# A change to a kernel

A Trainium2 kernel in raw Bass. Each change is traced through the code before it is run; then its result is given, and at the end why.

## The inputs

From the reference program:

~~~python
kernel_name = 'mk_adaln_attn_ffn_d1_seqx_r8_5d1dbd'
~~~

The reference program's inputs, by name, type and shape:

~~~text
x: float32 [64, 32, 512]
itok_B_0_15: int32 [64]
itok_B_9_3973: int32 [64]
L0_cond_weights: float32 [16, 32, 32]
L0_attn_Wqkv: float32 [512, 384]
L0_attn_bqkv: float32 [384]
L0_attn_Wo: float32 [128, 512]
L0_attn_bo: float32 [512]
L0_cond2_conv_w: float32 [1, 1, 5]
L0_ffn_weight: float32 [512, 512]
L0_ffn_bias: float32 [512]
~~~

## The kernel

This version passes the check below. Parts that the changes do not touch are left out, as marked.

~~~python
from contextlib import ExitStack
import concourse.bass as bass
from concourse import mybir
ALU = mybir.AluOpType
ACT = mybir.ActivationFunctionType
AX = mybir.AxisListType
F32 = mybir.dt.float32
F32R = mybir.dt.float32r
BF16 = mybir.dt.bfloat16
I32 = mybir.dt.int32
U32 = mybir.dt.uint32
P = 128
SUB = 2
PART_ROWS = (0, 32, 64)
AHEAD = 5
BLOCK = 32
E4M3_MAX = 448.0
E4M3_EMAX = 8
ROUND_GAIN = float(2 ** 20)
ROUND_FLOOR = 1.5 * 2.0 ** -6 * ROUND_GAIN
EXP_MASK = 0x7F800000
MANTISSA = 1 << 23
AMAX_FLOOR = 2.0 ** (E4M3_EMAX - 126)
# ... lines 24 to 37 left out
):
    B, C, T = x.shape
    D = wo.shape[0]
    N = ffn_w.shape[0]
    TAPS = conv_w.shape[2]
    JB = P // C
    TILES = B * C // P
    UNITS = TILES // SUB
    TC = T // P
    NB = T // BLOCK
    TOK = SUB * P
    WBLOCKS = N // TOK
    STEPS = UNITS + WBLOCKS
    QSCALE = float(D) ** -0.5
# ... lines 52 to 55 left out
    with ExitStack() as ctx:
        def sb(name, shape, dt):
            return ctx.enter_context(nc.sbuf_tensor(name, shape, dt))
        def pb(name, shape, dt):
            return ctx.enter_context(nc.psum_tensor(name, shape, dt))
        def sem(name):
            return ctx.enter_context(nc.semaphore(name))
# ... lines 63 to 104 left out
        eg = sb("eg", [P, 2, SUB], F32)
# ... lines 106 to 109 left out
        prob_n = sb("prob_n", [P, SUB, C], F32)
        prob_t = sb("prob_t", [P, SUB, P], F32)
# ... lines 112 to 115 left out
        gate_den = sb("gate_den", [P, SUB], F32)
        gate = sb("gate", [P, SUB], F32)
        amax = sb("amax", [P, 2, SUB, NB], F32)
        amax_g = sb("amax_g", [P, SUB, NB], F32)
        amax_e = sb("amax_e", [P, SUB, NB], F32)
        scale = sb("scale", [P, 2, SUB, NB], F32)
        inv = sb("inv", [P, SUB, NB], F32)
        inv_g = sb("inv_g", [P, SUB, NB], F32)
# ... lines 124 to 134 left out
        ps_v = pb("ps_v", [P, TOK], F32)
# ... lines 136 to 140 left out
        ps_tr = pb("ps_tr", [P, TC, TOK], BF16)
# ... lines 142 to 148 left out
        bo_loaded = sem("bo_loaded")
        ffn_w_loaded = [sem(f"ffn_w_loaded{v}") for v in range(WBLOCKS)]
        bias_loaded = sem("bias_loaded")
        taps_loaded = sem("taps_loaded")
# ... lines 153 to 158 left out
        same_done = sem("same_done")
        prob_t_zeroed = sem("prob_t_zeroed")
        ident_done = sem("ident_done")
        ones_done = sem("ones_done")
# ... lines 163 to 183 left out
        ysum_done = sem("ysum_done")
        gate_exp_done = sem("gate_exp_done")
        ffn_done = sem("ffn_done")
        ffn_out_done = sem("ffn_out_done")
# ... lines 188 to 194 left out
        v_turned = sem("v_turned")
        v_copied = sem("v_copied")
        scores_done = sem("scores_done")
        negmax_done = sem("negmax_done")
        prob_inv_done = sem("prob_inv_done")
        prob_n_done = sem("prob_n_done")
        prob_t_done = sem("prob_t_done")
        pv_done = sem("pv_done")
        o_hi_done = sem("o_hi_done")
        o_lo_done = sem("o_lo_done")
        xb_done = sem("xb_done")
        conv_done = sem("conv_done")
        gate_den_done = sem("gate_den_done")
        gate_done = sem("gate_done")
        amax_g_done = sem("amax_g_done")
        inv_g_done = sem("inv_g_done")
        amax_done = sem("amax_done")
        amax_e_done = sem("amax_e_done")
        scale_done = sem("scale_done")
        inv_done = sem("inv_done")
        h_done = sem("h_done")
        h_mag_done = sem("h_mag_done")
        h_sum_done = sem("h_sum_done")
        h_round_done = sem("h_round_done")
        h_clip_done = sem("h_clip_done")
        xq_done = sem("xq_done")
        tr_done = sem("tr_done")
        xq_t_done = sem("xq_t_done")
        block = ctx.enter_context(nc.Block())
        def is_unit(u):
            return 0 <= u < UNITS
        def ffn_bank(u, t):
            return ps_ffn[:] if u < UNITS - 2 or t == 0 else \
                ps_mix[u - (UNITS - 2)][:].rearrange("p c k -> p (c k)")
        def dequantise(engine, v, t0=0, t1=SUB):
            engine.wait_ge(h_clip_done, SUB * v + t1)
            engine.wait_ge(scale_done, v + 1)
            if v >= 2:
                engine.wait_ge(tr_done, SUB * (v - 1))
            engine.tensor_tensor(
                xq[:, v % 2, t0:t1].rearrange("p t (n k) -> p (t n) k", k=BLOCK),
                h_clip[:, v % 2, t0:t1].rearrange("p t (n k) -> p (t n) k", k=BLOCK),
                scale[:, v % 2, t0:t1].rearrange("p t n -> p (t n)").unsqueeze(2)
                .to_broadcast([P, (t1 - t0) * NB, BLOCK]), ALU.mult) \
                .then_inc(xq_done, t1 - t0)
        def final_sum(engine, u, t):
            engine.wait_ge(ffn_out_done, SUB * u + t + 1)
            engine.wait_ge(x2_done, SUB * u + t + 1)
            if u >= 1:
                engine.wait_ge(stored[t], 16 * u)
            engine.tensor_tensor(result[:, t, :], ffn_out[:, t, :], x2[:, u % 3, t, :],
                                 ALU.add) \
                .then_inc(result_done if u < UNITS - 1 else last_result_done, 1)
        def gather_mix_w(queue, u, t):
            i = SUB * u + t
            for j in range(JB):
                b = i * JB + j
                k = queue.value_load(cond_row[0:1, b:b + 1], min_val=0,
                                     max_val=cond_w.shape[0] - 1)
                queue.dma_start(mix_w[C * j:C * (j + 1), u, t, C * j:C * (j + 1)],
                                cond_w[bass.ds(k, 1)].rearrange("k c d -> (k c) d")) \
                    .then_inc(mix_w_loaded[i], 16)
        @block.sync
        def _(sp):
            def load_x(u, t):
                nc.sync.dma_start(x_sb[:, u, t, :], x_v[SUB * u + t]).then_inc(x_loaded[u], 16)
            def store(u):
                for t in range(SUB):
                    if u < UNITS - 1:
                        sp.wait_ge(result_done, SUB * u + t + 1)
                    else:
                        sp.wait_ge(last_result_done, t + 1)
                    nc.sync.dma_start(out_v[SUB * u + t], result[:, t, :]) \
                        .then_inc(stored[t], 16)
# ... lines 269 to 274 left out
            gather_mix_w(nc.sync, 0, 0)
            for u in range(1, UNITS):
                nc.sync.dma_start(x_sb[:, u], x_v[SUB * u:SUB * (u + 1)].rearrange("i p t -> p i t")) \
                    .then_inc(x_loaded[u], 32)
                for t in range(SUB):
                    gather_mix_w(nc.sync, u, t)
                if u >= AHEAD:
                    store(u - AHEAD)
            for u in range(UNITS - AHEAD, UNITS):
                store(u)
            for t in range(SUB):
                sp.wait_ge(stored[t], 16 * UNITS)
        @block.gpsimd
        def _(pool):
# ... lines 289 to 297 left out
            nc.gpsimd.memset(bias_rows[:], 0.0).then_inc(bias_rows_zeroed, 1)
            nc.gpsimd.memset(prob_t[:], 0.0).then_inc(prob_t_zeroed, 1)
            nc.gpsimd.memset(ones[:], 1.0).then_inc(ones_done, 1)
            def residual(u):
                pool.wait_ge(x_loaded[u], 32)
                if u == 0:
                    pool.wait_ge(bo_loaded, 16)
                if u >= 2:
                    pool.wait_ge(x2_done, SUB * (u - 1))
                nc.gpsimd.tensor_tensor(xb[:, u % 2], x_sb[:, u],
                                        bo_row[:].to_broadcast([P, SUB, T]), ALU.add) \
                    .then_inc(xb_done, 1)
            def split_mix_lo(u, t):
                if u >= 2 and t == 0:
                    pool.wait_ge(v_done, u - 1)
                pool.wait_ge(mix_f_done, SUB * u + t + 1)
                tok = slice(t * P, (t + 1) * P)
                nc.gpsimd.tensor_tensor(xc_lo[:, u % 2, :, tok], mix_f[:, u % 2, :, tok],
                                        xc_hi[:, u % 2, :, tok].bitcast(F32), ALU.subtract) \
                    .then_inc(xc_lo_done, 1)
# ... lines 318 to 342 left out
        def _(pe):
            def mix(u):
                for t in range(SUB):
                    pe.wait_ge(x_loaded[u], 32)
                    pe.wait_ge(mix_w_loaded[SUB * u + t], 16 * JB)
                    if u >= 1:
                        pe.wait_ge(mix_f_done, SUB * (u - 1) + t + 1)
                    for c in range(TC):
                        mm = nc.tensor.matmul(ps_mix[t][:, c, :], x_sb[:, u, t, c * P:(c + 1) * P],
                                              mix_w[:, u, t, :], start=True, stop=True)
                    mm.then_inc(mix_done, 1)
            def passes(u):
                hi, lo = xc_hi[:, u % 2], xc_lo[:, u % 2]
                return [(a, b, c) for a, b in ((wqkv_hi, hi), (wqkv_lo, hi), (wqkv_hi, lo))
                        for c in range(TC)]
            def project_qk(u, which, first=0, last=3):
                if which == 0 and first == 0:
                    if u == 0:
                        pe.wait_ge(wqkv_hi_done, 1)
                        pe.wait_ge(wqkv_lo_done, 1)
                    else:
                        pe.wait_ge(k_copied, u)
                    pe.wait_ge(xc_hi_done, SUB * (u + 1))
                steps = passes(u)
                for n in range(first * TC, last * TC):
                    w, xt, c = steps[n]
                    if n == 2 * TC and which == 0:
                        pe.wait_ge(xc_lo_done, SUB * (u + 1))
                    mm = nc.tensor.matmul(ps_qk[:, which, :], w[:, c, which * D:(which + 1) * D],
                                          xt[:, c, :], start=(n == 0), stop=(n == len(steps) - 1))
                if which == 1:
                    mm.then_inc(qk_done, 1)
            def project_v(u):
                if u >= 1:
                    pe.wait_ge(v_copied, u)
                steps = passes(u)
                for n, (w, xt, c) in enumerate(steps):
                    mm = nc.tensor.matmul(ps_v[:], w[:, c, 2 * D:3 * D], xt[:, c, :],
                                          start=(n == 0), stop=(n == len(steps) - 1))
                mm.then_inc(v_done, 1)
            def turn_v(u):
                if u == 0:
                    pe.wait_ge(ident_done, 2)
                pe.wait_ge(v_t_copied, u + 1)
                for t in range(SUB):
                    tok = slice(t * P, (t + 1) * P)
                    mm = nc.tensor.transpose(ps_v[:, tok], v_t[:, tok], ident_f[:])
                mm.then_inc(v_turned, 1)
            def scores(u):
                pe.wait_ge(q_copied, u + 1)
                pe.wait_ge(k_copied, u + 1)
                if u >= 1:
                    pe.wait_ge(o_hi_done, u)
                    pe.wait_ge(o_lo_done, u)
                for t in range(SUB):
                    for j in range(JB):
                        tok = slice(t * P + j * C, t * P + (j + 1) * C)
                        mm = nc.tensor.matmul(ps_s[j * C:(j + 1) * C, t, :], q_t[:, u % 2, tok],
                                              k_t[:, u % 2, tok], start=True, stop=True)
                mm.then_inc(scores_done, 1)
            def attend(u):
                pe.wait_ge(v_copied, u + 1)
                pe.wait_ge(prob_t_done, JB * (u + 1))
                pe.wait_ge(exp_done, SUB * (u + 1))
                for t in range(SUB):
                    mm = nc.tensor.matmul(ps_o[:, t * P:(t + 1) * P], v_sb[:, u % 2, t, :],
                                          prob_t[:, t, :], start=True, stop=True)
                mm.then_inc(pv_done, 1)
            def project_out(u, t):
                if u == 0 and t == 0:
                    pe.wait_ge(wo_hi_done, 1)
                    pe.wait_ge(wo_lo_done, 1)
                if t == 0:
                    pe.wait_ge(o_hi_done, u + 1)
                    pe.wait_ge(o_lo_done, u + 1)
                if t == 0 and u > 0:
                    pe.wait_ge(gate_exp_done, SUB * u)
                if t > 0:
                    pe.wait_ge(x2_done, SUB * u + t)
                tok = slice(t * P, (t + 1) * P)
                for n, (o, w) in enumerate(((o_hi, wo_hi), (o_hi, wo_lo), (o_lo, wo_hi))):
                    mm = nc.tensor.matmul(ps_wo[:], o[:, tok], w[:], start=(n == 0), stop=(n == 2))
                mm.then_inc(wo_done, 1)
            def convolve(u):
                if u == 0:
                    pe.wait_ge(band_done, 1)
                pe.wait_ge(ysum_done, SUB * (u + 1))
                nc.tensor.matmul(ps_conv, band[:], ysum[:], start=True, stop=True) \
                    .then_inc(conv_done, 1)
            def transpose(v, t):
                if v == 0:
                    pe.wait_ge(ident_done, 1)
                pe.wait_ge(xq_done, SUB * v + t + 1)
                if v >= 1 and t == 0:
                    pe.wait_ge(xq_t_done, SUB * v)
                for c in range(TC):
                    mm = nc.tensor.transpose(ps_tr[:, c, t * P:(t + 1) * P],
                                             xq[:, v % 2, t, c * P:(c + 1) * P], ident[:])
                mm.then_inc(tr_done, 1)
            def ffn(u, t):
                if u == 0 and t == 0:
                    pe.wait_ge(bias_done, len(PART_ROWS))
                    pe.wait_ge(ones_done, 1)
                pe.wait_ge(xq_t_done, SUB * (WBLOCKS + u) + t + 1)
                bank = ffn_bank(u, t)
                if u >= UNITS - 2 and t > 0:
                    pe.wait_ge(mix_f_done, TILES)
                elif u == UNITS - 1:
                    pe.wait_ge(ffn_out_done, SUB * u - 1)
                elif u > 0 or t > 0:
                    pe.wait_ge(ffn_out_done, SUB * u + t)
                nc.tensor.matmul(bank, ones[:], bias_rows[:], start=True, stop=False)
                for c in range(TC):
                    mm = nc.tensor.matmul(bank, xq_t[:, u % 2, c, t * P:(t + 1) * P],
                                          wq_t[:, c, :], start=False, stop=(c == TC - 1))
                mm.then_inc(ffn_done, 1)
            mix(0)
            project_qk(0, 0)
            project_qk(0, 1)
            mix(1)
            scores(0)
            project_v(0)
            for s in range(STEPS):
                for t in range(SUB if s < STEPS - 1 else 0):
                    transpose(s, t)
                if is_unit(s + 1):
                    project_qk(s + 1, 0, 0, 2)
                if is_unit(s):
                    turn_v(s)
                if is_unit(s + 1):
                    project_qk(s + 1, 0, 2, 3)
                if is_unit(s):
                    attend(s)
                if s == STEPS - 1:
                    transpose(s, 0)
                if is_unit(s - 2):
                    ffn(s - 2, 0)
                if is_unit(s):
                    project_out(s, 0)
                if is_unit(s + 2):
                    mix(s + 2)
                if is_unit(s):
                    project_out(s, 1)
                if is_unit(s + 1):
                    project_qk(s + 1, 1)
                if s == STEPS - 1:
                    transpose(s, 1)
                if is_unit(s - 2):
                    ffn(s - 2, 1)
                if is_unit(s):
                    convolve(s)
                if is_unit(s + 1):
                    scores(s + 1)
                if is_unit(s + 1):
                    project_v(s + 1)
        @block.scalar
        def _(act):
            nc.scalar.dma_start(wqkv_f[:], wqkv.rearrange("(c p) f -> p c f", p=P)) \
                .then_inc(wqkv_loaded, 16)
# ... lines 502 to 505 left out
            def late_loads():
                nc.scalar.dma_start(bias_row[:], ffn_b.partition_broadcast(P)) \
                    .then_inc(bias_loaded, 16)
                nc.scalar.dma_start(bo_row[:, 0, :], bo.partition_broadcast(P)) \
                    .then_inc(bo_loaded, 16)
                nc.scalar.dma_start(wo_f[:], wo).then_inc(wo_loaded, 16)
                nc.scalar.dma_start(ffn_w_f[:, SUB:2 * SUB],
                                    ffn_w[TOK:2 * TOK].rearrange("(n p) t -> p n t", p=P)) \
                    .then_inc(ffn_w_loaded[1], 16)
            def split_weights():
                act.wait_ge(wqkv_loaded, 16)
                nc.scalar.activation(wqkv_hi[:], wqkv_f[:], ACT.Copy).then_inc(wqkv_hi_done, 1)
                act.wait_ge(bqkv_loaded, 16)
                nc.scalar.mul(bq_scaled[:], bqkv_sb[:, 0:1], QSCALE).then_inc(bq_done, 1)
            def split_wo():
                act.wait_ge(wo_loaded, 16)
                nc.scalar.activation(wo_hi[:], wo_f[:], ACT.Copy).then_inc(wo_hi_done, 1)
            def exp_scores(u):
                act.wait_ge(negmax_done, u + 1)
                if u >= 1:
                    act.wait_ge(prob_n_done, u)
                for t in range(SUB):
                    nc.scalar.activation(prob[:, t, :], ps_s[:, t, :], ACT.Exp,
                                         bias=negmax[:, t:t + 1],
                                         accum_out=psum_row[:, t:t + 1]).then_inc(exp_done, 1)
            def copy_mix(u):
                if u >= 2:
                    act.wait_ge(v_done, u - 1)
                    act.wait_ge(xc_lo_done, SUB * (u - 1))
                for t in range(SUB):
                    act.wait_ge(mix_done, SUB * u + t + 1)
                    tok = slice(t * P, (t + 1) * P)
                    nc.scalar.activation(xc_hi[:, u % 2, :, tok], ps_mix[t][:], ACT.Copy) \
                        .then_inc(xc_hi_done, 1)
                    nc.scalar.activation(mix_f[:, u % 2, :, tok], ps_mix[t][:], ACT.Copy) \
                        .then_inc(mix_f_done, 1)
            def magnitude(v):
                if v >= 2:
                    act.wait_ge(h_round_done, SUB * (v - 1))
                for t in range(SUB):
                    act.wait_ge(h_done, SUB * v + t + 1)
                    nc.scalar.activation(h_mag[:, v % 2, t, :], h[:, v % 2, t, :], ACT.Abs,
                                         scale=ROUND_GAIN).then_inc(h_mag_done, 1)
            def copy_o_hi(u):
                act.wait_ge(pv_done, u + 1)
                if u >= 1:
                    act.wait_ge(wo_done, SUB * u)
                nc.scalar.activation(o_hi[:], ps_o, ACT.Copy).then_inc(o_hi_done, 1)
            def copy_qk(u):
                act.wait_ge(qk_done, u + 1)
                if u == 0:
                    act.wait_ge(bq_done, 1)
                if u >= 2:
                    act.wait_ge(scores_done, u - 1)
                nc.scalar.activation(q_t[:, u % 2], ps_qk[:, 0, :], ACT.Identity,
                                     bias=bq_scaled[:], scale=QSCALE).then_inc(q_copied, 1)
                nc.scalar.activation(k_t[:, u % 2], ps_qk[:, 1, :], ACT.Identity,
                                     bias=bqkv_sb[:, 1:2]).then_inc(k_copied, 1)
            def copy_v_t(u):
                act.wait_ge(v_done, u + 1)
                if u >= 1:
                    act.wait_ge(v_turned, u)
                nc.scalar.activation(v_t[:], ps_v[:], ACT.Identity, bias=bqkv_sb[:, 2:3]) \
                    .then_inc(v_t_copied, 1)
            def copy_v(u):
                act.wait_ge(v_turned, u + 1)
                if u >= 2:
                    act.wait_ge(pv_done, u - 1)
                nc.scalar.activation(v_sb[:, u % 2], ps_v[:].rearrange("p (t d) -> p t d", t=SUB),
                                     ACT.Copy).then_inc(v_copied, 1)
            def exp_gate(u):
                act.wait_ge(conv_done, u + 1)
                if u == 0:
                    act.wait_ge(neg_len_done, 1)
                if u >= 2:
                    act.wait_ge(gate_den_done, u - 1)
                for t in range(SUB):
                    i = SUB * u + t
                    nc.scalar.activation(eg[:, u % 2, t:t + 1], ps_conv[:, t:t + 1], ACT.Exp,
                                         scale=neg_len_inv[:, i:i + 1]).then_inc(gate_exp_done, 1)
            def copy_transposed(v, t0=0, t1=SUB):
                act.wait_ge(tr_done, SUB * v + t1)
                if v >= WBLOCKS + 2:
                    act.wait_ge(ffn_done, SUB * (v - WBLOCKS - 1))
                dst = wq_t[:, :, v * TOK:(v + 1) * TOK] if v < WBLOCKS else xq_t[:, v % 2]
                cols = slice(t0 * P, t1 * P)
                nc.scalar.activation(dst[:, :, cols], ps_tr[:, :, cols], ACT.Copy) \
                    .then_inc(xq_t_done, t1 - t0)
            def copy_ffn(u, t):
                act.wait_ge(ffn_done, SUB * u + t + 1)
                if u >= 1:
                    act.wait_ge(result_done, SUB * (u - 1) + t + 1)
                nc.scalar.activation(ffn_out[:, t, :], ffn_bank(u, t), ACT.Copy).then_inc(ffn_out_done, 1)
            split_weights()
            late_loads()
            copy_mix(0)
            magnitude(0)
            split_wo()
            copy_qk(0)
            copy_mix(1)
            exp_scores(0)
            copy_v_t(0)
            for s in range(STEPS):
                copy_transposed(s, 0, SUB if s < STEPS - 1 else 1)
                if is_unit(s):
                    copy_v(s)
                    copy_o_hi(s)
                if s + 1 < STEPS:
                    magnitude(s + 1)
                if is_unit(s - 2) and s < STEPS - 1:
                    copy_ffn(s - 2, 0)
                if is_unit(s + 2):
                    copy_mix(s + 2)
                if is_unit(s + 1):
                    copy_qk(s + 1)
                if s == STEPS - 1:
                    copy_transposed(s, 1, SUB)
                    copy_ffn(s - 2, 0)
# ... lines 624 to 632 left out
        def _(dve):
            def iotas():
                dve.wait_ge(iota_done, 2)
                nc.vector.tensor_copy(pos_f[:], pos_i[:]).then_inc(iota_f_done, 1)
                nc.vector.tensor_copy(diag_f[:], diag_i[:]).then_inc(iota_f_done, 1)
                dve.wait_ge(iota_f_done, 2)
                nc.vector.tensor_scalar(ident[:], diag_f[:], float(TAPS // 2), None, ALU.is_equal) \
                    .then_inc(ident_done, 1)
                nc.vector.tensor_scalar(ident_f[:], diag_f[:], float(TAPS // 2), None,
                                        ALU.is_equal).then_inc(ident_done, 1)
            def lengths():
                dve.wait_ge(len_loaded, 16)
                for j in range(JB):
                    p = slice(j * C, (j + 1) * C)
                    nc.vector.tensor_copy(len_f[p, :],
                                          len_i[p, :].rearrange("p (i j) -> p i j", j=JB)[:, :, j]) \
                        .then_inc(len_f_done, 1)
                dve.wait_ge(len_f_done, JB)
                nc.vector.reciprocal(len_inv[:], len_f[:]).then_inc(len_inv_done, 1)
                dve.wait_ge(len_inv_done, 1)
                nc.vector.tensor_scalar(neg_len_inv[:], len_inv[:], -1.0, None, ALU.mult) \
                    .then_inc(neg_len_done, 1)
            def band_matrix():
                nc.vector.memset(same[:], 0.0).then_inc(same_zeroed, 1)
                dve.wait_ge(same_zeroed, 1)
                for j in range(JB):
                    p = slice(j * C, (j + 1) * C)
                    nc.vector.memset(same[p, p], 1.0).then_inc(same_done, 1)
                dve.wait_ge(taps_loaded, 16)
                for k in range(TAPS):
                    nc.vector.tensor_scalar(band_k[:, k, :], diag_f[:], float(k), taps[:, k:k + 1],
                                            ALU.is_equal, ALU.mult).then_inc(band_parts, 1)
                dve.wait_ge(band_parts, TAPS)
                dve.wait_ge(same_done, JB)
                for k in range(1, TAPS):
                    if k >= 2:
                        dve.wait_ge(band_sums, k - 1)
                    nc.vector.tensor_tensor(band_k[:, 0, :], band_k[:, 0, :], band_k[:, k, :],
                                            ALU.add).then_inc(band_sums, 1)
                dve.wait_ge(band_sums, TAPS - 1)
                nc.vector.tensor_tensor(band[:], band_k[:, 0, :], same[:], ALU.mult) \
                    .then_inc(band_done, 1)
            def split_bias():
                dve.wait_ge(bias_loaded, 16)
                dve.wait_ge(bias_rows_zeroed, 1)
                rest = bias_row
                n = 0
                for k, row in enumerate(PART_ROWS):
                    if k < 2:
                        nc.vector.tensor_copy(bias_part[:, k, :], rest[:]).then_inc(bias_chain, 1)
                        n += 1
                        dve.wait_ge(bias_chain, n)
                        nc.vector.tensor_tensor(bias_rest[:, k, :], rest[:], bias_part[:, k, :],
                                                ALU.subtract).then_inc(bias_chain, 1)
                        n += 1
                        nc.vector.tensor_copy(bias_rows[row:row + 1, :],
                                              bias_part[row:row + 1, k, :]).then_inc(bias_done, 1)
                        dve.wait_ge(bias_chain, n)
                        rest = bias_rest[:, k, :]
                    else:
                        nc.vector.tensor_copy(bias_rows[row:row + 1, :], rest[row:row + 1, :]) \
                            .then_inc(bias_done, 1)
            def score_max(u):
                dve.wait_ge(scores_done, u + 1)
                if u >= 1:
                    dve.wait_ge(exp_done, SUB * u)
                nc.vector.tensor_reduce(negmax[:], ps_s, AX.X, ALU.max, negate=True) \
                    .then_inc(negmax_done, 1)
            def softmax_steps(u):
                dve.wait_ge(exp_done, SUB * (u + 1))
                nc.vector.reciprocal(prob_inv[:], psum_row[:]).then_inc(prob_inv_done, 1)
                yield
                dve.wait_ge(prob_inv_done, u + 1)
                nc.vector.tensor_tensor(prob_n[:], prob[:],
                                        prob_inv[:].unsqueeze(2).to_broadcast([P, SUB, C]),
                                        ALU.mult).then_inc(prob_n_done, 1)
                yield
                dve.wait_ge(prob_n_done, u + 1)
                if u == 0:
                    dve.wait_ge(prob_t_zeroed, 1)
                else:
                    dve.wait_ge(pv_done, u)
                for j in range(JB):
                    p = slice(j * C, (j + 1) * C)
                    nc.vector.transpose(prob_t[p, :, p], prob_n[p]).then_inc(prob_t_done, 1)
            def copy_o_lo(u):
                dve.wait_ge(o_hi_done, u + 1)
                nc.vector.tensor_tensor(o_lo[:], ps_o, o_hi[:].bitcast(F32), ALU.subtract) \
                    .then_inc(o_lo_done, 1)
            def residual_sum(u, t):
                if t == 0:
                    dve.wait_ge(xb_done, u + 1)
                if u >= 3:
                    dve.wait_ge(result_done, SUB * (u - 3) + t + 1)
                dve.wait_ge(wo_done, SUB * u + t + 1)
                nc.vector.tensor_tensor(x2[:, u % 3, t, :], ps_wo[:], xb[:, u % 2, t, :],
                                        ALU.add).then_inc(x2_done, 1)
            def masked_sums(u):
                if u >= 1:
                    dve.wait_ge(conv_done, u)
                for t in range(SUB):
                    i = SUB * u + t
                    dve.wait_ge(x2_done, i + 1)
                    nc.vector.scalar_tensor_tensor(out=masked[:, t, :], in0=pos_f[:],
                                                   scalar=len_f[:, i:i + 1], in1=x2[:, u % 3, t, :],
                                                   op0=ALU.is_lt, op1=ALU.mult,
                                                   accum_out=ysum[:, t:t + 1]) \
                        .then_inc(ysum_done, 1)
            def block_max(v, t):
                if v < WBLOCKS:
                    dve.wait_ge(ffn_w_loaded[v], 16)
                    src = ffn_w_f[:, SUB * v:SUB * (v + 1)]
                else:
                    dve.wait_ge(x2_done, SUB * (v - WBLOCKS) + t + 1)
                    src = x2[:, (v - WBLOCKS) % 3]
                nc.vector.tensor_reduce(amax[:, v % 2, t, :],
                                        src[:, t, :].rearrange("p (n k) -> p n k", k=BLOCK),
                                        AX.X, ALU.max, apply_absolute_value=True) \
                    .then_inc(amax_done, 1)
            def gate_steps(v):
                u = v - WBLOCKS
                top = amax[:, v % 2]
                if v >= WBLOCKS:
                    g = gate[:].unsqueeze(2).to_broadcast([P, SUB, NB])
                    dve.wait_ge(gate_exp_done, SUB * (u + 1))
                    nc.vector.tensor_scalar(gate_den[:], eg[:, u % 2], 1.0, None, ALU.add) \
                        .then_inc(gate_den_done, 1)
                    yield
                    dve.wait_ge(gate_den_done, u + 1)
                    nc.vector.reciprocal(gate[:], gate_den[:]).then_inc(gate_done, 1)
                    yield
                    dve.wait_ge(gate_done, u + 1)
                    dve.wait_ge(amax_done, SUB * (v + 1))
                    nc.vector.tensor_tensor(amax_g[:], top, g, ALU.mult).then_inc(amax_g_done, 1)
                    yield
                    dve.wait_ge(amax_g_done, u + 1)
                    top = amax_g[:]
                dve.wait_ge(amax_done, SUB * (v + 1))
                nc.vector.tensor_scalar(amax_e[:].bitcast(U32), top.bitcast(U32), EXP_MASK, None,
                                        ALU.bitwise_and).then_inc(amax_e_done, 1)
                yield
                dve.wait_ge(amax_e_done, v + 1)
                if v >= 2:
                    dve.wait_ge(xq_done, SUB * (v - 1))
                nc.vector.tensor_scalar(scale[:, v % 2], amax_e[:], AMAX_FLOOR,
                                        2.0 ** -E4M3_EMAX, ALU.max, ALU.mult) \
                    .then_inc(scale_done, 1)
                yield
                dve.wait_ge(scale_done, v + 1)
                nc.vector.tensor_scalar(inv[:].bitcast(I32), scale[:, v % 2].bitcast(I32), -1.0,
                                        float(254 * MANTISSA), ALU.mult, ALU.add) \
                    .then_inc(inv_done, 1)
                yield
                dve.wait_ge(inv_done, v + 1)
                if v >= WBLOCKS:
                    nc.vector.tensor_tensor(inv_g[:], inv[:], g, ALU.mult).then_inc(inv_g_done, 1)
                    yield
                    dve.wait_ge(inv_g_done, u + 1)
            def scaled(v):
                src = ffn_w_f[:, SUB * v:SUB * (v + 1)] if v < WBLOCKS else x2[:, (v - WBLOCKS) % 3]
                by = inv if v < WBLOCKS else inv_g
                for t in range(SUB):
                    nc.vector.tensor_tensor(
                        h[:, v % 2, t, :].rearrange("p (n k) -> p n k", k=BLOCK),
                        src[:, t, :].rearrange("p (n k) -> p n k", k=BLOCK),
                        by[:, t, :].unsqueeze(2).to_broadcast([P, NB, BLOCK]), ALU.mult) \
                        .then_inc(h_done, 1)
            def round_sum(v):
                for t in range(SUB):
                    dve.wait_ge(h_mag_done, SUB * v + t + 1)
                    nc.vector.scalar_tensor_tensor(out=h_sum[:, t, :], in0=h_mag[:, v % 2, t, :],
                                                   scalar=ROUND_FLOOR, in1=h[:, v % 2, t, :],
                                                   op0=ALU.max, op1=ALU.add) \
                        .then_inc(h_sum_done, 1)
            def round_back(v, t0=0, t1=SUB):
                dve.wait_ge(h_sum_done, SUB * v + t1)
                nc.vector.scalar_tensor_tensor(out=h_round[:, t0:t1], in0=h_mag[:, v % 2, t0:t1],
                                               scalar=ROUND_FLOOR, in1=h_sum[:, t0:t1],
                                               op0=ALU.max, op1=ALU.subtract) \
                    .then_inc(h_round_done, t1 - t0)
                dve.wait_ge(h_round_done, SUB * v + t1)
                if v >= 2:
                    dve.wait_ge(xq_done, SUB * (v - 1))
                nc.vector.tensor_scalar(h_clip[:, v % 2, t0:t1], h_round[:, t0:t1], E4M3_MAX,
                                        -E4M3_MAX, ALU.min, ALU.max) \
                    .then_inc(h_clip_done, t1 - t0)
            nc.vector.memset(mix_w[:], 0.0).then_inc(mix_w_zeroed, 1)
            iotas()
            lengths()
            def drained(steps):
                for _ in steps:
                    pass
            block_max(0, 0)
            block_max(0, 1)
            drained(gate_steps(0))
            scaled(0)
            band_matrix()
            round_sum(0)
            round_back(0)
            block_max(1, 0)
            block_max(1, 1)
            split_bias()
            score_max(0)
            for s in range(STEPS):
                small = [gate_steps(s + 1)] if s + 1 < STEPS else []
                small += [softmax_steps(s)] if is_unit(s) else []
                while small:
                    small = [c for c in small if next(c, 0) is None]
                if s + 1 < STEPS:
                    scaled(s + 1)
                if is_unit(s):
                    copy_o_lo(s)
                if s + 1 < STEPS:
                    round_sum(s + 1)
                if is_unit(s):
                    residual_sum(s, 0)
                if s + 1 < STEPS - 1:
                    round_back(s + 1)
                elif s + 1 == STEPS - 1:
                    for t in range(SUB):
                        round_back(s + 1, t, t + 1)
                        if t == 0:
                            dve.wait_ge(xq_done, SUB * (s + 1))
                        dequantise(nc.vector, s + 1, t, t + 1)
                if is_unit(s):
                    residual_sum(s, 1)
                    masked_sums(s)
                    block_max(s + WBLOCKS, 0)
                if is_unit(s + 1):
                    score_max(s + 1)
                if is_unit(s):
                    block_max(s + WBLOCKS, 1)
            for t in range(SUB):
                final_sum(nc.vector, UNITS - 1, t)
_INS = ['x', 'itok_B_0_15', 'itok_B_9_3973', 'L0_cond_weights', 'L0_attn_Wqkv', 'L0_attn_bqkv', 'L0_attn_Wo',
        'L0_attn_bo', 'L0_cond2_conv_w', 'L0_ffn_weight', 'L0_ffn_bias']
_OUTS = [((64, 32, 512), 'float32')]
def kernel(**inputs):
    import numpy as _np
    import concourse.bacc as _bacc
    from concourse import mybir as _mybir
    from concourse.bass_utils import run_bass_kernel_spmd as _run
    nc = _bacc.Bacc("TRN2", target_bir_lowering=False, num_devices=1)
    arrays, args = {}, []
    for name in _INS:
        a = _np.ascontiguousarray(inputs[name])
        arrays[f"in_{name}_dram"] = a
        args.append(nc.dram_tensor(f"in_{name}_dram", a.shape, _mybir.dt.from_np(a.dtype), kind="ExternalInput").ap())
    for i, (shape, dtype) in enumerate(_OUTS):
        dt = _mybir.dt.from_np(_np.dtype(dtype))
        args.append(nc.dram_tensor(f"out_{i}_dram", shape, dt, kind="ExternalOutput").ap())
    adaln_attn_ffn_kernel(nc, *args)
    r = _run(nc, [arrays], core_ids=[0])
    got = tuple(r.results[0][f"out_{i}_dram"] for i in range(len(_OUTS)))
    return got[0]
~~~

## The check

Each version is built for the chip and then run in the instruction-level simulator with its race detector on. The run must end, and the outputs must be finite and agree with the reference within bounds. A version can fail by a data race, a semaphore race, a deadlock, NaN or inf, wrong values, a read of memory that it has not written, or a refusal by the build. The simulator fills memory that was never written with NaN and refuses most reads of bytes that still belong to an earlier tile. The race detector takes semaphore waits and drains, with what follows from them, as order. Queue order serves between TensorE's matmuls and transposes, except in the row-tile case below; on another engine it does not order a compute instruction's write after an earlier compute instruction's read, whatever the distance. It also counts as data races, when nothing orders them, two engines on one PSUM bank and 32-partition quadrant, reads included; two matmuls from different row tiles of one tiling mode into one bank and quadrant; and two Pool instructions in which different Q7 cores both read or both write the same 16 partitions, the cores being counted from each operand's start partition. A wait on an engine's compute instruction covers its earlier compute instructions. Most reads of SBUF or PSUM bytes last written under another tensor's name are refused, padding included.

## Change 1, to the kernel above

~~~diff
--- before.py
+++ after.py
@@ -463,7 +463,7 @@
             scores(0)
             project_v(0)
             for s in range(STEPS):
-                for t in range(SUB if s < STEPS - 1 else 0):
+                for t in range(SUB):
                     transpose(s, t)
                 if is_unit(s + 1):
                     project_qk(s + 1, 0, 0, 2)
@@ -473,8 +473,6 @@
                     project_qk(s + 1, 0, 2, 3)
                 if is_unit(s):
                     attend(s)
-                if s == STEPS - 1:
-                    transpose(s, 0)
                 if is_unit(s - 2):
                     ffn(s - 2, 0)
                 if is_unit(s):
@@ -485,8 +483,6 @@
                     project_out(s, 1)
                 if is_unit(s + 1):
                     project_qk(s + 1, 1)
-                if s == STEPS - 1:
-                    transpose(s, 1)
                 if is_unit(s - 2):
                     ffn(s - 2, 1)
                 if is_unit(s):
@@ -698,23 +694,23 @@
                     dve.wait_ge(exp_done, SUB * u)
                 nc.vector.tensor_reduce(negmax[:], ps_s, AX.X, ALU.max, negate=True) \
                     .then_inc(negmax_done, 1)
-            def softmax_steps(u):
+            def softmax_inverse(u):
                 dve.wait_ge(exp_done, SUB * (u + 1))
                 nc.vector.reciprocal(prob_inv[:], psum_row[:]).then_inc(prob_inv_done, 1)
-                yield
+            def softmax_divide(u):
                 dve.wait_ge(prob_inv_done, u + 1)
                 nc.vector.tensor_tensor(prob_n[:], prob[:],
                                         prob_inv[:].unsqueeze(2).to_broadcast([P, SUB, C]),
                                         ALU.mult).then_inc(prob_n_done, 1)
-                yield
-                dve.wait_ge(prob_n_done, u + 1)
-                if u == 0:
-                    dve.wait_ge(prob_t_zeroed, 1)
-                else:
-                    dve.wait_ge(pv_done, u)
-                for j in range(JB):
-                    p = slice(j * C, (j + 1) * C)
-                    nc.vector.transpose(prob_t[p, :, p], prob_n[p]).then_inc(prob_t_done, 1)
+            def softmax_turn(u, j):
+                if j == 0:
+                    dve.wait_ge(prob_n_done, u + 1)
+                    if u == 0:
+                        dve.wait_ge(prob_t_zeroed, 1)
+                    else:
+                        dve.wait_ge(pv_done, u)
+                p = slice(j * C, (j + 1) * C)
+                nc.vector.transpose(prob_t[p, :, p], prob_n[p]).then_inc(prob_t_done, 1)
             def copy_o_lo(u):
                 dve.wait_ge(o_hi_done, u + 1)
                 nc.vector.tensor_tensor(o_lo[:], ps_o, o_hi[:].bitcast(F32), ALU.subtract) \
@@ -749,48 +745,53 @@
                                         src[:, t, :].rearrange("p (n k) -> p n k", k=BLOCK),
                                         AX.X, ALU.max, apply_absolute_value=True) \
                     .then_inc(amax_done, 1)
-            def gate_steps(v):
+            def gate_denominator(v):
                 u = v - WBLOCKS
-                top = amax[:, v % 2]
-                if v >= WBLOCKS:
-                    g = gate[:].unsqueeze(2).to_broadcast([P, SUB, NB])
-                    dve.wait_ge(gate_exp_done, SUB * (u + 1))
-                    nc.vector.tensor_scalar(gate_den[:], eg[:, u % 2], 1.0, None, ALU.add) \
-                        .then_inc(gate_den_done, 1)
-                    yield
-                    dve.wait_ge(gate_den_done, u + 1)
-                    nc.vector.reciprocal(gate[:], gate_den[:]).then_inc(gate_done, 1)
-                    yield
-                    dve.wait_ge(gate_done, u + 1)
+                dve.wait_ge(gate_exp_done, SUB * (u + 1))
+                nc.vector.tensor_scalar(gate_den[:], eg[:, u % 2], 1.0, None, ALU.add) \
+                    .then_inc(gate_den_done, 1)
+            def gate_value(v):
+                dve.wait_ge(gate_den_done, v - WBLOCKS + 1)
+                nc.vector.reciprocal(gate[:], gate_den[:]).then_inc(gate_done, 1)
+            def gated_max(v):
+                dve.wait_ge(gate_done, v - WBLOCKS + 1)
+                dve.wait_ge(amax_done, SUB * (v + 1))
+                nc.vector.tensor_tensor(amax_g[:], amax[:, v % 2],
+                                        gate[:].unsqueeze(2).to_broadcast([P, SUB, NB]), ALU.mult) \
+                    .then_inc(amax_g_done, 1)
+            def scale_exponent(v):
+                if v < WBLOCKS:
+                    top = amax[:, v % 2]
                     dve.wait_ge(amax_done, SUB * (v + 1))
-                    nc.vector.tensor_tensor(amax_g[:], top, g, ALU.mult).then_inc(amax_g_done, 1)
-                    yield
-                    dve.wait_ge(amax_g_done, u + 1)
+                else:
                     top = amax_g[:]
-                dve.wait_ge(amax_done, SUB * (v + 1))
+                    dve.wait_ge(amax_g_done, v - WBLOCKS + 1)
                 nc.vector.tensor_scalar(amax_e[:].bitcast(U32), top.bitcast(U32), EXP_MASK, None,
                                         ALU.bitwise_and).then_inc(amax_e_done, 1)
-                yield
+            def scale_value(v):
                 dve.wait_ge(amax_e_done, v + 1)
                 if v >= 2:
                     dve.wait_ge(xq_done, SUB * (v - 1))
                 nc.vector.tensor_scalar(scale[:, v % 2], amax_e[:], AMAX_FLOOR,
                                         2.0 ** -E4M3_EMAX, ALU.max, ALU.mult) \
                     .then_inc(scale_done, 1)
-                yield
+            def scale_inverse(v):
                 dve.wait_ge(scale_done, v + 1)
                 nc.vector.tensor_scalar(inv[:].bitcast(I32), scale[:, v % 2].bitcast(I32), -1.0,
                                         float(254 * MANTISSA), ALU.mult, ALU.add) \
                     .then_inc(inv_done, 1)
-                yield
+            def gated_inverse(v):
                 dve.wait_ge(inv_done, v + 1)
-                if v >= WBLOCKS:
-                    nc.vector.tensor_tensor(inv_g[:], inv[:], g, ALU.mult).then_inc(inv_g_done, 1)
-                    yield
-                    dve.wait_ge(inv_g_done, u + 1)
+                nc.vector.tensor_tensor(inv_g[:], inv[:],
+                                        gate[:].unsqueeze(2).to_broadcast([P, SUB, NB]), ALU.mult) \
+                    .then_inc(inv_g_done, 1)
             def scaled(v):
                 src = ffn_w_f[:, SUB * v:SUB * (v + 1)] if v < WBLOCKS else x2[:, (v - WBLOCKS) % 3]
                 by = inv if v < WBLOCKS else inv_g
+                if v < WBLOCKS:
+                    dve.wait_ge(inv_done, v + 1)
+                else:
+                    dve.wait_ge(inv_g_done, v - WBLOCKS + 1)
                 for t in range(SUB):
                     nc.vector.tensor_tensor(
                         h[:, v % 2, t, :].rearrange("p (n k) -> p n k", k=BLOCK),
@@ -819,12 +820,11 @@
             nc.vector.memset(mix_w[:], 0.0).then_inc(mix_w_zeroed, 1)
             iotas()
             lengths()
-            def drained(steps):
-                for _ in steps:
-                    pass
             block_max(0, 0)
             block_max(0, 1)
-            drained(gate_steps(0))
+            scale_exponent(0)
+            scale_value(0)
+            scale_inverse(0)
             scaled(0)
             band_matrix()
             round_sum(0)
@@ -834,33 +834,59 @@
             split_bias()
             score_max(0)
             for s in range(STEPS):
-                small = [gate_steps(s + 1)] if s + 1 < STEPS else []
-                small += [softmax_steps(s)] if is_unit(s) else []
-                while small:
-                    small = [c for c in small if next(c, 0) is None]
-                if s + 1 < STEPS:
+                attends, quantises = is_unit(s), s + 1 < STEPS
+                gates = quantises and s + 1 >= WBLOCKS
+                if gates:
+                    gate_denominator(s + 1)
+                if attends:
+                    softmax_inverse(s)
+                if s == UNITS:
+                    round_back(s)
+                if gates:
+                    gate_value(s + 1)
+                if attends:
+                    softmax_divide(s)
+                if gates:
+                    gated_max(s + 1)
+                if attends:
+                    softmax_turn(s, 0)
+                if quantises:
+                    scale_exponent(s + 1)
+                if attends:
+                    softmax_turn(s, 1)
+                if quantises:
+                    scale_value(s + 1)
+                if attends:
+                    softmax_turn(s, 2)
+                if quantises:
+                    scale_inverse(s + 1)
+                if attends:
+                    softmax_turn(s, 3)
+                if gates:
+                    gated_inverse(s + 1)
+                if quantises:
                     scaled(s + 1)
-                if is_unit(s):
+                if attends:
                     copy_o_lo(s)
-                if s + 1 < STEPS:
+                if quantises:
                     round_sum(s + 1)
-                if is_unit(s):
+                if attends:
                     residual_sum(s, 0)
-                if s + 1 < STEPS - 1:
+                if s + 1 < UNITS:
                     round_back(s + 1)
-                elif s + 1 == STEPS - 1:
+                elif s == STEPS - 2:
                     for t in range(SUB):
                         round_back(s + 1, t, t + 1)
                         if t == 0:
                             dve.wait_ge(xq_done, SUB * (s + 1))
                         dequantise(nc.vector, s + 1, t, t + 1)
-                if is_unit(s):
+                if attends:
                     residual_sum(s, 1)
                     masked_sums(s)
                     block_max(s + WBLOCKS, 0)
                 if is_unit(s + 1):
                     score_max(s + 1)
-                if is_unit(s):
+                if attends:
                     block_max(s + WBLOCKS, 1)
             for t in range(SUB):
                 final_sum(nc.vector, UNITS - 1, t)
~~~

### Trace

1. The diff in order.
 - PE, top of the step loop: `for t in range(SUB if s < STEPS - 1 else 0)` becomes `for t in range(SUB)`. The transposes of the last step move to the top of it, touching `ps_tr`, `xq`, `tr_done` and `xq_done`.
 - PE: the separate `transpose(s, 0)` before `ffn(s - 2, 0)` goes.
 - PE: the separate `transpose(s, 1)` between `ffn(s - 2, 0)` and `ffn(s - 2, 1)` goes.
 - DVE: `softmax_steps` is split into `softmax_inverse`, `softmax_divide` and `softmax_turn(u, j)` (`prob_inv`, `prob_n`, `prob_t`).
 - DVE: `gate_steps` is split into seven functions (`gate_den`, `gate`, `amax_g`, `amax_e`, `scale`, `inv`, `inv_g`). The last wait moves into `scaled`.
 - DVE: `drained(gate_steps(0))` becomes three calls.
 - DVE: the step loop interleaves these by hand. `round_back(8)` moves from step 7 into step 8 under `if s == UNITS`.

2. Numbers. B = 64, C = 32, T = 512 come from the output shape. JB = 4, TILES = 16, UNITS = 8, TC = 4, NB = 16, TOK = 256. The loads name `ffn_w_loaded[1]` with `TOK:2 * TOK`, and the ffn output is T = 512 wide, so N = 512, WBLOCKS = 2, STEPS = 10. The last step is s = 9.

3. PE at s = 9, before the change. `is_unit(9)`, `is_unit(10)` and `is_unit(11)` are false and `is_unit(7)` is true. The order was transpose(9,0), ffn(7,0), transpose(9,1), ffn(7,1). After the change it is transpose(9,0), transpose(9,1), ffn(7,0), ffn(7,1).
 What waits stand before transpose(9,1)? Its own are `pe.wait_ge(xq_done, SUB * v + t + 1)`, which is 20. The `xq_t_done` wait needs `t == 0`. The wait that came along with ffn(7,0), `pe.wait_ge(xq_t_done, SUB * (WBLOCKS + u) + t + 1)` = 19, now comes after it.

4. Who else uses `ps_tr` then? ACT at s = 9 still runs `copy_transposed(s, 0, SUB if s < STEPS - 1 else 1)`, which is copy_transposed(9, 0, 1). It waits `tr_done` >= 19 and `ffn_done` >= 2 * (9 - 3) = 12, then reads `ps_tr[:, :, 0:128]`. tr_done reaches 19 when transpose(9,0) ends. PE goes on to transpose(9,1), writing `ps_tr[:, c, 128:256]`.
 Columns are disjoint, but is the bank? `ps_tr` is [128, 4, 256] BF16, so 4 * 256 * 2 = 2048 bytes per partition, exactly one bank, over all four quadrants. The Trainium skill's PSUM page says a TensorE write and a ScalarE read on one bank and quadrant collide even at disjoint columns.

5. Could `xq_done` = 20 order the copy before transpose(9,1)? The increments to 19 and 20 come from DVE at s = 8: `dequantise(nc.vector, s + 1, t, t + 1)`. For t = 1 the waits are h_clip_done 20, scale_done 10 and tr_done 16. Upstream, round_sum(9) waits h_mag_done 20, given by ACT's magnitude(9) in ACT step s = 8. That comes before copy_transposed(9, 0, 1) in ACT's queue, so it says nothing about that copy. `xq_done` 18 comes from the dequantise of block 8, which precedes transpose(8,·) and thus the copy too.
 In the opposite direction, the copy asks for tr_done 19, not 20, so it does not wait for transpose(9,1). Neither direction has an edge. The unprinted ACT lines 624 to 632 cannot add a PE wait. The two accesses are unordered: a PSUM bank conflict.

6. Does the new PE order deadlock before that? transpose(9,1) needs xq_done 20, whose chain needs magnitude(9) (ACT s = 8, after copy_transposed(8), tr_done 18) and the clip of block 9. ffn(7,0) and ffn(7,1) are not needed by it; copy_transposed(9,0,1) needs ffn_done 12, from ffn(5,1) at PE s = 7. The chain moves.

7. `round_back(8)` in step 8. Originally `s + 1 < STEPS - 1` ran it for blocks 1 to 8; now `s + 1 < UNITS` runs 1 to 7, s = 7 runs none, and s = 8 runs block 8, then block 9 in halves. Each block is clipped once. It stands after gate_denominator(9), which waits gate_exp_done 16, fed by convolve(7) at PE s = 7; nothing there needs block 8's xq. magnitude(9) needs h_round_done 16, reached by block 7. The write of `h_round` follows a wait on h_sum_done 18, an instruction later than the clip of block 7. round_sum(9) rewrites `h_sum` after the wait on h_round_done 18 inside round_back(8). `h_clip` slot 0 is guarded by xq_done 14. No cycle and no lost order. The dequantise of block 8 is in lines left out, but its printed wait is on h_clip_done 18, still supplied.

8. DVE small steps, write after read with no queue order granted.
 - `gate` is rewritten after gate_den_done(u + 1), later than gated_inverse of the previous block.
 - `gate_den` is rewritten after an earlier gate_done wait that covers its reader.
 - `amax_g` follows gate_done, later than the previous scale_exponent.
 - `amax_e` has its reader covered by scale_inverse's scale_done wait.
 - `inv` follows scale_done(v + 1), `inv_g` follows inv_done(v + 1), both later than the previous scaled.
 - `prob_inv` has its reader covered by the prob_n_done wait.
 - `prob_n` follows prob_inv_done(u + 1), later than the previous turns.

9. Reads after writes. `scaled` waits inv_done for v < 2 and inv_g_done = v - 1 otherwise. scale_exponent for v >= 2 waits amax_g_done, and gated_max waited amax_done. softmax_turn with j = 1 to 3 relies on the waits of j = 0 already executed on DVE; four turns give JB increments, matching attend's `JB * (u + 1)`. At s = 0, v = 1 is ungated and s = 1 gates u = 0. At s = 8 attends is false and gates true; at s = 9 both are false. The split is sound.

10. Weighing. The DVE rewrite holds. The removed separation on PE drops the only order, xq_t_done 19, between ACT's read of the first half of `ps_tr` and PE's write of the second half in the same 2 KiB bank. Values might well be right in timing, yet the detector looks for order and finds none. The forecast is a data race on `ps_tr` in the last step.

Verdict before the run: it fails with a data race (chance of passing: 4 in 100).

### Result

The version failed with a data race.

~~~text
PsumBankConflict: PSUM bank conflict (core 0): PE WRITE(ps_tr) and the earlier Activation READ(ps_tr) both use PSUM bank 6, partitions 0-31, and nothing orders them: the earlier instruction is Activation instruction #158 and engine PE is only synchronized with Activation instructions through #155.
Prior Instruction I-2420 : ACT Activation wait:S[ffn_done]>=12 out=[dt.bfloat16@xq_t_set+1024:[[2048, 128], [256, 4], [1, 128]]] in=[dt.bfloat16@ps_tr_set:[[1024, 128], [256, 4], [1, 128]], 0, 1, 0] func=ActivationFunctionType.Copy  update:S[xq_t_done]++1
Current Instruction I-2053 :  PE Matmult wait:S[xq_done]>=20 out=[dt.bfloat16@ps_tr_set+128:[[1024, 128], [1, 128]]] in=[dt.bfloat16@ident_set:[[128, 128], [1, 128]], dt.bfloat16@xq_set+1536:[[2048, 128], [1, 128]]] start_tensor_calc=True stop_tensor_calc=True is_transpose=True tile_size=(128, 128) tile_position=(0, 0) 
~~~

## Trying a fix

Steps 4 and 5 found this. I-2420 is `copy_transposed(9, 0, 1)` reading `ps_tr`; I-2053 is `transpose(9, 1)`, held only by `xq_done` 20. A repair needs `xq_t_done` 19 before that transpose; waiting there keeps the merged transpose loop.

~~~diff
--- before.py
+++ after.py
@@ -436,4 +436,6 @@
                 if v >= 1 and t == 0:
                     pe.wait_ge(xq_t_done, SUB * v)
+                if v == STEPS - 1 and t > 0:
+                    pe.wait_ge(xq_t_done, SUB * v + t)
                 for c in range(TC):
                     mm = nc.tensor.transpose(ps_tr[:, c, t * P:(t + 1) * P],
~~~

The count 19 comes from the first-half copy, so PE writes the second half only after that read. That copy needs `tr_done` 19 and `ffn_done` 12, both supplied earlier on PE, so no cycle arises. The increment to 20 needs `tr_done` 20 and thus follows the wait. Earlier blocks are untouched, since their copy takes both halves. The main remaining risk is a fault in the final copies or sums, which the first stop could have hidden. Chance of passing: 95 in 100.

The patched version passed the check.

The run confirms that the wait for `xq_t_done` 19 closes the reported pair and that no hidden fault follows in the simulator; the patched version was not run on a chip. It cures the fault. It gives up the overlap of the second half's transposes with the copy of the first half, and PE holds ffn(7, 0) behind them. That overlap would be free of the conflict only with the second half in another bank.

## Why change 1 failed

The deciding rule is that two engines may not touch one PSUM bank and quadrant unordered, even at disjoint columns; it is in the check and in the Trainium skill's PSUM page. Before the change, ffn(7, 0) stood between the two transposes, and its own wait covered the copy.

On a chip the result would be at risk if the two accesses overlap in time: the PSUM page reports a collision error and mostly wrong data for the colliding reader. This version was not run on a chip.

The trace in hindsight. The forecast before the change was run was right. Step 3 found the lost separation, and steps 4 and 5 decided it: one 2048-byte bank, and no edge in either direction. Step 5 touched the left-out ACT lines, but a PE wait cannot stand there. Step 7 left block 8's dequantise unseen. The patched version leaves the DVE rewrite untouched and passes, which settles the doubts of steps 7 to 9 for the simulator.

To carry over. When work on an engine is moved ahead of another call, list the waits that call carried. Where two engines access one PSUM bank and quadrant, even at disjoint bytes, check that none of those waits was the only thing that ordered the two accesses.
